# A change to a kernel

A Trainium2 kernel in raw Bass. Each change is traced through the code before it is run; then its result is given, and at the end why.

## The inputs

From the reference program:

~~~python
kernel_name = 'mk_recurrent_d2_jaxref_r8_8caf19'
~~~

The reference program's inputs, by name, type and shape:

~~~text
L0_attn_x: float32 [16, 256, 128]
L0_attn_W_w: float32 [384, 128]
L0_attn_W_b: float32 [384]
L0_attn_proj_w: float32 [128, 128]
L0_attn_proj_b: float32 [128]
L0_attn_ln_g: float32 [128]
L0_attn_ln_b: float32 [128]
L0_attn_rpb: float32 [511, 16]
L0_ffn_gate_W: float32 [128, 8]
L0_ffn_gate_b: float32 [8]
L0_ffn_W1: float32 [8, 128, 512]
L0_ffn_b1: float32 [8, 512]
L0_ffn_W2: float32 [8, 512, 128]
L0_ffn_b2: float32 [8, 128]
L1_attn_W_Q: float32 [128, 128]
L1_attn_W_K: float32 [128, 128]
L1_attn_W_V: float32 [128, 128]
L1_ffn_Wr: float32 [128, 8]
L1_ffn_rb: float32 [8]
L1_ffn_W1: float32 [8, 128, 256]
L1_ffn_W2: float32 [8, 256, 128]
L1_ffn_W3: float32 [8, 128, 256]
L1_ffn_Ws1: float32 [128, 256]
L1_ffn_Ws2: float32 [256, 128]
L1_ffn_Ws3: float32 [128, 256]
~~~

## The kernel

This version passes the check below. Parts that the changes do not touch are left out, as marked.

~~~python
from contextlib import ExitStack
import numpy as np
import concourse.bass as bass
from concourse import mybir
F32 = mybir.dt.float32
BF16 = mybir.dt.bfloat16
I32 = mybir.dt.int32
ALU = mybir.AluOpType
ACT = mybir.ActivationFunctionType
X = mybir.AxisListType.X
P = 128
B, S = 16, 256
NT = B * S // P
GT = 4
NG = NT // GT
H, HD = 16, 8
E = 8
F0 = 512
F1 = 256
SLOTS = 256
SHARED = B * S // SLOTS
ROUTED0 = (B * S + E * (SLOTS - 1)) // SLOTS
ROUTED1 = (2 * B * S + E * (SLOTS - 1)) // SLOTS
# ... lines 24 to 26 left out
XROW = P + 16
WCOLS1 = 6 * P
FIRST = 13
TOPS = 4
OF_DVE1 = tuple(range(6, B))
GATES = (0, 3, 1, 4, 2, 5, 6, 7)
LN_EPS = 1e-5
BIG = 1e30
# ... lines 35 to 41 stand in the diff
class Sems:
    before = None
    def __init__(self, nc, _):
        self.nc, self.stack, self.all = nc, ExitStack(), []
        self.old, Sems.before = Sems.before, self
    def __call__(self, name):
        self.all.append(self.stack.enter_context(self.nc.semaphore(name)))
        return self.all[-1]
# ... lines 50 to 57 left out
class Bias:
    def __init__(self, nc, ctx):
        self.q = ctx.enter_context(nc.sbuf_tensor("bias_q", [P, H, S], F32))
def build_constants(nc, R, D, bias):
    with ExitStack() as ctx:
# ... lines 63 to 66 left out
        bias_in, stats_ok, mv_ok = sem("c_bias_in"), sem("c_stats_ok"), sem("c_mv_ok")
        eps_ok, rstd_ok = sem("c_eps_ok"), sem("c_rstd_ok")
# ... lines 69 to 72 left out
        loads = [(R.gate_w[0][:], D["gate_W"]), (R.gate_w[1][:], D["Wr"]),
                 (R.gb[:], bass.AP(tensor=D["gate_b"].tensor, offset=0, ap=[[0, P], [1, E]])),
                 (R.rb[:], bass.AP(tensor=D["rb"].tensor, offset=0, ap=[[0, P], [1, E]])),
                 (R.w_qkv[:], D["w_qkv"]), (R.b_qk[:], D["b_qk"]),
                 (R.b_v[:], D["b_v"]), (R.w_proj[:], D["w_proj"]),
                 (R.b_proj[:], bass.AP(tensor=D["b_proj"].tensor, offset=0, ap=[[0, P], [1, P]])),
                 (R.ln_g[:], bass.AP(tensor=D["ln_g"].tensor, offset=0, ap=[[0, P], [1, P]])),
                 (R.ln_b[:], bass.AP(tensor=D["ln_b"].tensor, offset=0, ap=[[0, P], [1, P]])),
                 (R.w_x1[:], D["w_x1"])]
        @block.sync
        def _(sp):
# ... lines 84 to 87 left out
            sp.dma_start(bias.q[:], D["rpb_rows"]).then_inc(bias_in, 16)
# ... lines 89 to 91 left out
        def _(pool):
            pool.memset(R.blank[:], 0.0).then_inc(flags, 1)
            pool.memset(R.xn[:, :, P:XROW], 0.0).then_inc(flags, 1)
# ... lines 95 to 117 left out
        def _(dve):
            dve.memset(R.zero32[:], 0.0)
            dve.wait_ge(x_in, 16)
            with dve.Fori(0, NG) as g:
                for k in range(GT):
                    dve.bn_stats(stats[:, bass.ds(GT * g + k, 1), :], R.x[:, GT * g + k, :]).then_inc(stats_ok, 1)
            dve.wait_ge(stats_ok, NT)
            for t in range(NT):
                dve.bn_aggr(R.mean_var[:, t, :], stats[:, t, :]).then_inc(mv_ok, 1)
            dve.wait_ge(loaded, 16 * len(loads))
            dve.tensor_copy(bv_wide[:], R.b_v[:].to_broadcast([P, P])).then_inc(bv_wide_ok, 1)
# ... lines 129 to 134 left out
def wait_if(eng, sem, value):
    if not isinstance(value, int) or value > 0:
        eng.wait_ge(sem, value)
# ... lines 138 to 141 left out
def row_rstd(pool, R, mv_ok, eps_ok, rstd_ok):
    pool.wait_ge(mv_ok, NT)
    pool.tensor_tensor(R.var_eps[:], R.mean_var[:, :, 1], R.eps[:].to_broadcast([P, NT]), ALU.add).then_inc(eps_ok, 1)
    pool.wait_ge(eps_ok, 1)
    pool.tensor_tensor(R.rstd[:], R.var_eps[:], R.neg_half[:].to_broadcast([P, NT]), ALU.pow).then_inc(rstd_ok, 1)
def layer_norm_gate(nc, R, D, bias):
    tag = "n0_"
    with ExitStack() as ctx:
        sem = Sems(nc, ctx)
        ctx.callback(sem.done)
        def sb(name, shape, dt=F32):
            return ctx.enter_context(nc.sbuf_tensor(tag + name, shape, dt))
        xn = [sb(f"xn{u}", [P, GT, P]) for u in range(2)]
        xt = [sb(f"xt{u}", [P, GT * P]) for u in range(2)]
# ... lines 156 to 158 left out
        turned, xt_ok = sem.pair(tag + "turned"), sem.pair(tag + "xt_ok")
# ... lines 160 to 164 left out
        def _(sp):
            sem.clear_old(sp)
            def pair(sp, j):
                for u in range(2):
# ... lines 169 to 172 left out
                    sp.dma_start(R.xt[:, bass.ds(GT * P * g, GT * P)], xt[u][:]).then_inc(xt_kept[u], 16)
# ... lines 174 to 178 left out
        def _(dve):
            def centre(dve, j):
                for u in range(2):
                    wait_if(dve, turned[u], j)
                    wait_if(dve, xn_kept[u], 16 * j)
                    for k in range(GT):
                        t = GT * (2 * j + u) + k
                        dve.tensor_scalar(xn[u][:, k, :], R.x[:, t, :], R.mean_var[:, t, 0:1],
                                          R.rstd[:, bass.ds(t, 1)], ALU.subtract, ALU.mult).then_inc(xn_ok[u], 1)
# ... lines 188 to 212 left out
        def _(pe):
            def turn(pe, j):
                for u in range(2):
# ... lines 216 to 219 left out
                    mm.then_inc(turned[u], 1)
# ... lines 221 to 233 left out
        def _(act):
            def pair(act, j):
                for u in range(2):
                    wait_if(act, turned[u], j + 1)
                    wait_if(act, gated[u], j)
                    wait_if(act, xt_kept[u], 16 * j)
                    act.activation(xt[u][:], pt[u][:], ACT.Copy).then_inc(xt_ok[u], 1)
            pairs_of_groups(act, pair)
def route(nc, R, D, layer, f):
# ... lines 243 to 245 left out
    with ExitStack() as ctx:
        sem = Sems(nc, ctx)
        ctx.callback(sem.done)
        def sb(name, shape, dt=F32):
            return ctx.enter_context(nc.sbuf_tensor(tag + name, shape, dt))
# ... lines 251 to 258 left out
        tiles, last, start = sb("tiles", [P, E]), sb("last", [P, E]), sb("start", [P, E])
        before = sb("before", [P, ROUTED1, E])
# ... lines 261 to 265 left out
        zeroed = sem(tag + "zeroed")
        if layer == 1:
# ... lines 268 to 272 left out
            down_ok, y_ok = sem(tag + "down_ok"), sem(tag + "y_ok")
# ... lines 274 to 325 left out
        def _(sp):
            sem.clear_old(sp)
            if layer == 0:
                sp.wait_ge(zeroed, blank_slots(sp, R, D["slots0"], ROUTED0, zeroed))
        @block.gpsimd
        def _(pool):
# ... lines 332 to 336 left out
            else:
                for i in range(SHARED0):
# ... lines 339 to 341 left out
                    pool.tensor_tensor(hid[u][:], lin[u][:], pre[u][:], ALU.mult).then_inc(hid_ok, 1)
        @block.scalar
        def _(act):
            def read_up(i):
# ... lines 346 to 349 left out
                act.activation(lin[u][:], ph[u][0][:], ACT.Copy).then_inc(read_ok, 1)
            def read_y(i):
                act.wait_ge(down_ok, i + 1)
                act.activation(f.shared[:, 2 * i:2 * i + 2, :], py[i % 2][:, 0:2 * P].rearrange("p (k d) -> p k d", k=2),
                               ACT.Copy).then_inc(y_ok, 1)
# ... lines 355 to 361 left out
        def _(pe):
# ... lines 363 to 369 left out
            def down(i):
                u = i % 2
                wait_if(pe, y_ok, i - 1)
                pe.wait_ge(hid_ok, i + 1)
                for k in range(2):
                    for c in range(2):
                        at = c * SLOTS + k * P
# ... lines 377 to 394 left out
def blank_slots(eng, R, slots, tiles, done):
    n = 4
    for i in range(0, tiles, n):
        m = (min(i + n, tiles) - i) * SLOTS // P
        eng.dma_start(slots[i * SLOTS:i * SLOTS + m * P, 0:P].rearrange("(n p) d -> p n d", p=P),
                      R.blank[:].unsqueeze(1).to_broadcast([P, m, P])).then_inc(done, 16)
    return 16 * -(-tiles // n)
# ... lines 402 to 405 left out
def experts0(nc, R, D):
    tag = "e0_"
    tiles, ahead, C = ROUTED0, AHEAD[0], F0 // P
    with ExitStack() as ctx:
        sem = Sems(nc, ctx)
        ctx.callback(sem.done)
        def sb(name, shape, n=2, dt=F32):
            return [ctx.enter_context(nc.sbuf_tensor(f"{tag}{name}{u}", shape, dt)) for u in range(n)]
# ... lines 414 to 424 left out
        py = [ctx.enter_context(nc.psum_tensor(f"{tag}py{u}", [P, 512], F32)) for u in range(2)]
        in_ok = [sem(f"{tag}in_ok{r}") for r in range(ahead)]
        stored = [sem(f"{tag}stored{r}") for r in range(ahead)]
        turned, x_ok, up_ok, pre_ok = sem(tag + "turned"), sem(tag + "x_ok"), sem(tag + "up_ok"), sem(tag + "pre_ok")
        hid_ok, down_ok, y_ok = sem(tag + "hid_ok"), sem(tag + "down_ok"), sem(tag + "y_ok")
# ... lines 430 to 432 left out
        def over_tiles(eng, do, until=rounds, begin=0):
            at = begin
            if begin == 0:
                for r in range(ahead):
                    do(eng, 0, r)
                at = 1
# ... lines 439 to 449 left out
        def load(sp, j, r):
# ... lines 451 to 456 left out
            sp.dma_start(b_down[r][:], D["b2"][bass.ds(e, 1), :].to_broadcast([P, P])).then_inc(in_ok[r], 16)
        @block.sync
        def _(sp):
# ... lines 460 to 463 left out
            def tile(sp, j, r):
                i = ahead * j + r
                sp.wait_ge(y_ok, i + 1)
# ... lines 467 to 473 left out
        def turn(pe, j, r):
# ... lines 475 to 479 left out
            mm.then_inc(turned, 1)
# ... lines 481 to 490 left out
        def down(pe, j, r):
            i, u = ahead * j + r, r % 2
            wait_if(pe, y_ok, i - 1)
# ... lines 494 to 511 left out
        def x_copy(act, j, r):
            j, r, i = ring(j, r)
            act.wait_ge(turned, i + 1)
            wait_if(act, up_ok, 2 * (i - 1))
            act.activation(x_t[r % 2][:], pt[:, 0:SLOTS], ACT.Copy).then_inc(x_ok, 1)
# ... lines 517 to 535 left out
        def vector_up(dve, j, r):
# ... lines 537 to 539 left out
            for n in range(2):
                dve.wait_ge(up_ok, 2 * i + n + 1)
                wait_if(dve, hid_ok, 2 * (i - 1))
                dve.tensor_tensor(pre[u][:, 2 * n:2 * n + 2, :], ph[u][n][:],
                                  w[r][:, b_up + 2 * n:b_up + 2 * n + 2].unsqueeze(2).to_broadcast([P, 2, SLOTS]),
                                  ALU.add).then_inc(pre_ok, 1)
        def vector_down(dve, j, r):
# ... lines 547 to 550 left out
            dve.tensor_tensor(y_out[r][:], got, b_down[r][:].unsqueeze(1).to_broadcast([P, 2, P]), ALU.add
                              ).then_inc(y_ok, 1)
# ... lines 553 to 560 left out
def combine0(nc, R, D, f):
# ... lines 562 to 564 left out
    with ExitStack() as ctx:
# ... lines 566 to 568 left out
        def sb(name):
            return [ctx.enter_context(nc.sbuf_tensor(f"{tag}{name}{r}", [P, P], F32)) for r in range(ring)]
# ... lines 571 to 575 left out
        stats_ok, mv_ok = sem(tag + "stats_ok"), sem(tag + "mv_ok")
        eps_ok, rstd_ok = sem(tag + "eps_ok"), sem(tag + "rstd_ok")
        xn_ok, turned, xt_ok = sem(tag + "xn_ok"), sem(tag + "turned"), sem(tag + "xt_ok")
# ... lines 579 to 581 left out
        def _(pool):
            def inverse_std(o):
                tiles = slice(octet * o, octet * (o + 1))
                pool.wait_ge(mv_ok, octet * (o + 1))
                pool.tensor_tensor(R.var_eps[:, tiles], R.mean_var[:, tiles, 1], R.eps[:].to_broadcast([P, octet]),
                                   ALU.add).then_inc(eps_ok, 1)
                pool.wait_ge(eps_ok, o + 1)
                pool.tensor_tensor(R.rstd[:, tiles], R.var_eps[:, tiles], R.neg_half[:].to_broadcast([P, octet]),
                                   ALU.pow).then_inc(rstd_ok, 1)
# ... lines 591 to 608 left out
        def _(act):
            def copy_xt(g):
                act.wait_ge(turned, g + 1)
                act.activation(R.xt[:, GT * P * g:GT * P * (g + 1)], pt[g % 2][:], ACT.Copy).then_inc(xt_ok, 1)
# ... lines 613 to 625 left out
        def _(pe):
            def turn(g):
# ... lines 628 to 632 left out
                mm.then_inc(turned, 1)
            def router(g):
# ... lines 635 to 637 left out
                for k in range(GT):
                    t = GT * g + k
                    mm = pe.matmul(pg[g % 2][:, k * E:(k + 1) * E], R.xt[:, t * P:(t + 1) * P], R.gate_w[1][:],
# ... lines 641 to 648 left out
        def _(dve):
            def add(t):
# ... lines 651 to 654 left out
                dve.tensor_tensor(prod[r][:], R.s[:, t, :], gate[r][:], ALU.mult).then_inc(prod_ok, 1)
# ... lines 656 to 658 left out
                dve.tensor_tensor(R.x[:, t, :], R.x[:, t, :], prod[r][:], ALU.add).then_inc(x_ok, 1)
                if t:
                    aggregate(t - 1)
            def statistics(t):
                dve.wait_ge(x_ok, t + 1)
                dve.bn_stats(stats[:, t, :], R.x[:, t, :]).then_inc(stats_ok, 1)
            def aggregate(t):
                dve.wait_ge(stats_ok, t + 1)
                dve.bn_aggr(R.mean_var[:, t, :], stats[:, t, :]).then_inc(mv_ok, 1)
            def centre(t):
                dve.wait_ge(rstd_ok, t // octet + 1)
                dve.tensor_scalar(R.xn[:, t, 0:P], R.x[:, t, :], R.mean_var[:, t, 0:1], R.rstd[:, t:t + 1],
                                  ALU.subtract, ALU.mult).then_inc(xn_ok, 1)
            def logits(g):
                dve.wait_ge(gated, g + 1)
                dve.tensor_scalar(R.logits[:, GT * g:GT * (g + 1), :],
                                  pg[g % 2][:, 0:GT * E].rearrange("p (k e) -> p k e", e=E), SCALE1, None, ALU.mult
                                  ).then_inc(logits_ok, 1)
            for t in range(NT + behind):
                if t < NT:
                    add(t)
                if t == NT - 1:
                    statistics(t)
                    aggregate(t)
                if t >= behind:
                    centre(t - behind)
                    if (t - behind) % GT == GT - 1 and t - behind >= 2 * GT:
                        logits((t - behind) // GT - 2)
            logits(NG - 2)
# ... lines 688 to 695 stand in the diff
        def sb(name, shape, dt=F32):
            return ctx.enter_context(nc.sbuf_tensor(tag + name, shape, dt))
        def ps(name):
            return ctx.enter_context(nc.psum_tensor(tag + name, [P, 512], F32))
        part = [sb(f"part{u}", [P, PARTS, 2 * S], BF16) for u in range(2)]
        qst = [sb(f"qst{u}", [KROWS, H, S], BF16) for u in range(2)]
        kst = [sb(f"kst{u}", [KROWS, H, S], BF16) for u in range(2)]
        va = [sb(f"va{u}", [P, 2, 2, 2, QUAD, 32]) for u in range(2)]
        low = [sb(f"low{r}", [P, QUAD, P]) for r in range(args)]
        high = [sb(f"high{r}", [P, QUAD, S]) for r in range(args)]
        top = [sb(f"top{r}", [P, 2, QUAD]) for r in range(args)]
        prob = [[sb(f"prob{u}{x}", [P, S + P]) for x in range(QUAD)] for u in range(2)]
        o_raw, o_n, o_t = sb("o_raw", [P, 2, S]), sb("o_n", [P, 2, P]), sb("o_t", [P, S])
        rden = sb("rden", [P, 2 * H])
# ... lines 710 to 723 stand in the diff
        y = p_misc[:, S:2 * S].rearrange("p (t d) -> p t d", t=2)
        def at_parts(b, k, f):
            return ((b % 2 * 2 + k) * 2 + f) * PARTS * P // 2 * S
        def spill(sp, b):
            u = b % 2
            sp.wait_ge(s["part3"], b + 1)
            for f in range(2):
                wait_if(sp, stacked[u][f], 64 * (b // 2))
# ... lines 732 to 736 left out
        def stack(sp, b, f):
            u = b % 2
            wait_if(sp, s["scored"], H * (b - 2) + HALF * (f + 1))
            sp.wait_ge(spilled[u][f], 32 * (b // 2 + 1))
            heads = slice(HALF * f, HALF * (f + 1))
            src = bass.AP(tensor=D["parts"].tensor, offset=at_parts(b, 1, f),
                          ap=[[0, PARTS], [HALF * S, PARTS * HD], [1, HALF * S]])
            sp.dma_start(kst[u][:, heads, :], src).then_inc(stacked[u][f], 16)
            for i in range(PARTS):
                src = bass.AP(tensor=D["parts"].tensor, offset=at_parts(b, 0, f) + i * P // 2 * S,
# ... lines 747 to 752 stand in the diff
            for b in range(B):
# ... lines 754 to 775 stand in the diff
            b, h = m // quads, QUAD * (m % quads) + x
# ... lines 777 to 797 stand in the diff
            pe.transpose(bank[:, S:S + P], high[r][:, x, P:S], R.ident[:]).then_inc(s["turned"], 1)
# ... lines 799 to 806 stand in the diff
                    pe.wait_ge(s["ones_ok"], 4)
                wait_if(pe, s["o_raw_ok"], b)
            def early(x, start, stop):
                return pe.matmul(p_o[32 * x:32 * (x + 1), S * i2:S * (i2 + 1)], va[b % 2][:, 0, i1, i2, x, :],
                                 prob[m % 2][x][:, 0:S], start=start, stop=stop)
            def late(x):
                return pe.matmul(p_o[32 * x:32 * (x + 1), S * i2 + P:S * (i2 + 1)], va[b % 2][:, 1, i1, i2, x, :],
                                 prob[m % 2][x][:, S:S + P], start=False, stop=False)
            if i1 == 0:
                for x in range(QUAD):
                    early(x, True, False)
            for x in range(QUAD):
                mm = late(x)
            if i1 == 1:
                for x in range(QUAD):
                    mm = early(x, False, True)
# ... lines 823 to 829 stand in the diff
                    mm = pe.transpose(p_misc[:, at:at + P], o_raw[:, i2, q * P:(q + 1) * P], R.ident[:])
            mm.then_inc(s["o_turned"], 1)
        def turn_on(pe, b):
            pe.wait_ge(s["on_ok"], b + 1)
            for q in range(2):
                mm = pe.transpose(p_misc[:, q * P:(q + 1) * P], o_n[:, q, :], R.ident[:])
            mm.then_inc(s["on_turned"], 1)
        def project_o(pe, b):
            pe.wait_ge(s["o_t_ok"], b + 1)
            for q in range(2):
                mm = pe.matmul(p_misc[:, S + q * P:S + (q + 1) * P], o_t[:, q * P:(q + 1) * P], R.w_proj[:],
                               start=True, stop=True)
            mm.then_inc(s["projected"], 1)
        @block.tensor
        def _(pe):
            for b in range(3):
                project(pe, b)
                if b == 0:
                    values(pe, 0)
            for m in range(2):
                for x in range(QUAD):
                    score(pe, m, x)
            for n in range(last + 8):
                b, g = divmod(n, quads)
                for x in range(QUAD):
                    if n + 2 < last:
# ... lines 856 to 865 stand in the diff
                    turn_on(pe, b - 1)
                if g == 3 and 0 <= b - 1 < B:
                    project_o(pe, b - 1)
                if 1 <= n <= last:
                    weigh(pe, n - 1)
        def first_part(act, b):
            act.wait_ge(s["qk_mm"], b + 1)
            for f in range(2):
                wait_if(act, spilled[b % 2][f], 32 * (b // 2))
            for k in range(2):
                act.activation(part[b % 2][:, 0, k * S:(k + 1) * S], p_qk[:, k * S:(k + 1) * S], ACT.Identity,
                               bias=R.b_qk[:, k:k + 1]).then_inc(s["part1"], 1)
        def second_part(act, b):
            act.wait_ge(s["rest_ok"], 2 * (b + 1))
            act.activation(part[b % 2][:, 1, :], p_qk[:], ACT.Copy).then_inc(s["part2"], 1)
        def read_v(act, b):
            act.wait_ge(s["v_mm"], b + 1)
            wait_if(act, s["weighed"], quads * (b - 1))
            if b < 2:
                act.wait_ge(s["ones_ok"], 4)
            for k in range(2):
# ... lines 887 to 893 stand in the diff
            act.wait_ge(s["max_ok"], 2 * (QUAD * m + x + 1))
# ... lines 895 to 910 stand in the diff
            act.activation(o_raw[:].rearrange("p i q -> p (i q)"), p_o[:], ACT.Copy).then_inc(s["o_raw_ok"], 1)
        def copy_ot(act, b):
            act.wait_ge(s["on_turned"], b + 1)
            wait_if(act, s["projected"], b)
            act.activation(o_t[:], p_misc[:, 0:S], ACT.Copy).then_inc(s["o_t_ok"], 1)
        @block.scalar
        def _(act):
            for b in range(3):
                first_part(act, b)
# ... lines 920 to 947 stand in the diff
                                         ).then_inc(s["rest_ok"], 1)
        def third_part(dve, b):
            dve.wait_ge(s["part2"], b + 1)
            dve.tensor_tensor(part[b % 2][:, 2, :], p_qk[:], part[b % 2][:, 1, :], ALU.subtract
                              ).then_inc(s["part3"], 1)
        def row_max(dve, m, x):
            h, r = QUAD * (m % quads) + x, m % args
            n = QUAD * m + x
            if x == 0:
# ... lines 957 to 963 stand in the diff
            dve.wait_ge(s["o_turned"], b + 1)
            got = p_misc[:].rearrange("p (n c) -> p n c", c=2 * HD)
            dve.reciprocal(rden[:].unsqueeze(2), got[:, :, HD:HD + 1]).then_inc(s["rden_ok"], 1)
            dve.wait_ge(s["rden_ok"], b + 1)
            wait_if(dve, s["on_turned"], b)
            dve.tensor_tensor(o_n[:].rearrange("p q (n d) -> p (q n) d", d=HD), got[:, :, 0:HD],
                              rden[:].unsqueeze(2).to_broadcast([P, 2 * H, HD]), ALU.mult).then_inc(s["on_ok"], 1)
# ... lines 971 to 976 stand in the diff
        def aggregate(dve, b):
            dve.wait_ge(s["stats_ok"], 2 * (b + 1))
# ... lines 979 to 994 stand in the diff
                    row_max(dve, m, x)
# ... lines 996 to 1036 stand in the diff
                pool.memset(va[u][:], 0.0).then_inc(s["zeros_ok"], 1)
            pool.wait_ge(s["zeros_ok"], 2)
            for u in range(2):
                for k in range(2):
                    whole = va[u][:, k, :, :, :, :]
                    ones = bass.AP(tensor=whole.tensor, offset=whole.offset + HD,
                                   ap=[whole.ap[0], [2 * QUAD * 32 + 2 * HD, 2], [32, 2 * QUAD]])
                    pool.memset(ones, 1.0).then_inc(s["ones_ok"], 1)
            pool.memset(tails[:], 0.0).then_inc(s["tails_ok"], 1)
# ... lines 1046 to 1057 stand in the diff
    tag = "h1_"
    tiles, ahead, C = ROUTED1, AHEAD[1], F1 // P
    with ExitStack() as ctx:
        sem = Sems(nc, ctx)
        ctx.callback(sem.done)
        def sb(name, shape, n=None, dt=F32):
            if n is None:
                return ctx.enter_context(nc.sbuf_tensor(tag + name, shape, dt))
            return [ctx.enter_context(nc.sbuf_tensor(f"{tag}{name}{u}", shape, dt)) for u in range(n)]
        w = sb("w", [P, WCOLS1], ahead)
        x_in = sb("x_in", [P, 2, XROW], ahead)
        y_out = sb("y_out", [P, 2, P], ahead)
        x_t = sb("x_t", [P, SLOTS], 2)
        hid, pre = sb("hid", [P, C, SLOTS], 2), sb("pre", [P, C, SLOTS], 2)
# ... lines 1072 to 1074 left out
        prob, decayed = sb("prob", [P, 2, S]), sb("decayed", [P, 2, S])
        prob_t = sb("prob_t", [P, 2, S], 2)
        top = sb("top", [P, 2, GT, P], TOPS)
        hit, best = sb("hit", [P, NT, E]), sb("best", [P, NT])
        top_logit = sb("top_logit", [P, NT], 2)
        bank = [ctx.enter_context(nc.psum_tensor(f"{tag}k{n}", [P, 512], F32)) for n in range(8)]
        pt, ph, py = bank[0], [[bank[1], bank[2]], [bank[3], bank[4]]], [bank[5], bank[6]]
        p_v, p_a, p_b, p_s, p_p, p_o = bank[0], bank[1], bank[2], bank[3:5], bank[5:7], bank[7]
        s = {n: sem(tag + n) for n in (
            "sh_up", "sh_pre", "sh_hid", "sh_down", "sh_y",
            "turned", "x_ok", "up_ok", "pre_ok", "hid_ok", "down_ok", "y_ok",
            "steps", "diff_ok", "exps", "renamed",
            "qk_mm", "along_ok", "across_ok", "qk_ok", "v_mm", "v_ok", "scored", "max_ok", "prob_ok",
            "decayed_ok", "p_turned", "p_turned_ok", "summed", "rden_ok", "s_ok",
# ... lines 1089 to 1095 left out
        own = range(SHARED0, SHARED)
        n_own = len(own)
        first, rest = range(0, FIRST), range(FIRST, B)
# ... lines 1099 to 1103 left out
        def load_x(sp, i):
            r = i % ahead
            wait_if(sp, sent[r], 32 * (i // ahead))
            sp.dma_start(x_in[r][:], D["slots1"][SLOTS * i:SLOTS * (i + 1), :].rearrange("(t p) d -> p t d", p=P)
                         ).then_inc(x_ready[r], 16)
        def load_top(sp, g):
            r = g % TOPS
            wait_if(sp, s["mixed"], GT * (g - TOPS + 1))
            for n in range(2):
                at = n * B * S + GT * P * g
# ... lines 1114 to 1119 left out
        def _(sp):
# ... lines 1121 to 1136 left out
            for b in range(B):
                if b in OF_DVE1:
                    sp.wait_ge(s["dve_x"], 1 + OF_DVE1.index(b))
# ... lines 1140 to 1144 left out
        def _(pool):
# ... lines 1146 to 1148 left out
            def send_out(i):
                r = i % ahead
                pool.wait_ge(s["y_ok"], i + 1)
# ... lines 1152 to 1155 left out
            def decay_it(b):
                pool.wait_ge(s["prob_ok"], 2 * (b + 1))
                wait_if(pool, s["p_turned"], b)
                pool.tensor_tensor(decayed[:], prob[:], f.decay[:], ALU.mult).then_inc(s["decayed_ok"], 1)
            def gated(b):
                g, of = b // 2, slice(2 * b, 2 * b + 2)
                pool.wait_ge(s["gate_ok"], GATES.index(g) + 1)
                pool.wait_ge(s["s_ok"], 2 * (b + 1))
# ... lines 1164 to 1166 left out
                pool.tensor_tensor(R.x[:, of, :], R.x[:, of, :], R.s[:, of, :], ALU.add).then_inc(s["pool_x"], 1)
            halves = [range(0, NT // 2), range(NT // 2, NT)]
            def pace(n):
                if 2 <= n < 2 * n_own and n % 2 == 0:
                    pool.wait_ge(s["sh_down"], n // 2)
                if n >= 2 * n_own and (n - 2 * n_own) % 3 == 0:
                    pool.wait_ge(s["scored"], min((n - 2 * n_own) // 3 + 1, FIRST))
# ... lines 1174 to 1207 left out
        def turn(pe, i):
# ... lines 1209 to 1211 left out
            if i == 0:
                pe.wait_ge(s["v_ok"], FIRST)
            for k in range(2):
                mm = pe.transpose(pt[:, k * P:(k + 1) * P], x_in[r][:, k, 0:P], R.ident[:])
            mm.then_inc(s["turned"], 1)
        def up(pe, i):
# ... lines 1218 to 1223 left out
            if i == 1:
                pe.wait_ge(s["prob_ok"], 2 * FIRST)
# ... lines 1226 to 1229 left out
        def down(pe, i):
            r, u = i % ahead, i % 2
            wait_if(pe, s["y_ok"], i - 1)
# ... lines 1233 to 1252 left out
        def values(pe, b):
            wait_if(pe, s["v_ok"], b)
            if b == FIRST:
                pe.wait_ge(s["x_ok"], tiles)
            for k in range(2):
                at = S * b + k * P
                mm = pe.matmul(p_v[:, k * P:(k + 1) * P], R.xt[:, at:at + P], R.w_x1[:, 4 * P:5 * P],
                               start=True, stop=True)
            mm.then_inc(s["v_mm"], 1)
        def score(pe, b):
            u = b % 2
            pe.wait_ge(s["qk_ok"], b + 1)
            wait_if(pe, s["prob_ok"], 2 * (b - 1))
# ... lines 1266 to 1270 left out
            mm.then_inc(s["scored"], 1)
        def turn_p(pe, b):
# ... lines 1273 to 1277 left out
            if b == FIRST:
                pe.wait_ge(s["y_ok"], tiles)
# ... lines 1280 to 1284 left out
        def weigh(pe, b):
            u = b % 2
            pe.wait_ge(s["p_turned_ok"], b + 1)
            pe.wait_ge(s["v_ok"], b + 1)
            wait_if(pe, s["s_ok"], 2 * b)
# ... lines 1290 to 1335 left out
        def x_copy(act, i):
            act.wait_ge(s["turned"], i + 1)
            wait_if(act, s["up_ok"], i - 1)
            act.activation(x_t[i % 2][:], pt[:, 0:SLOTS], ACT.Copy).then_inc(s["x_ok"], 1)
# ... lines 1340 to 1344 left out
        def read_v(act, b):
            u = b % 2
            act.wait_ge(s["v_mm"], b + 1)
            wait_if(act, s["summed"], b - 1)
            act.activation(v[u][:].rearrange("p t d -> p (t d)"), p_v[:, 0:S], ACT.Copy).then_inc(s["v_ok"], 1)
        def exponent(act, b):
            act.wait_ge(s["max_ok"], b + 1)
            wait_if(act, s["decayed_ok"], b)
            wait_if(act, s["rden_ok"], b)
            for k in range(2):
                act.activation(prob[:, k, :], p_s[b % 2][:, k * S:(k + 1) * S], ACT.Exp, bias=neg_max[:, k:k + 1],
                               accum_out=total[:, k:k + 1]).then_inc(s["prob_ok"], 1)
# ... lines 1357 to 1362 left out
        def out(act, b):
            act.wait_ge(s["summed"], b + 1)
            act.wait_ge(s["rden_ok"], b + 1)
            for k in range(2):
                act.activation(R.s[:, 2 * b + k, :], p_o[:, k * P:(k + 1) * P], ACT.Copy,
                               scale=rden[b % 2][:, k:k + 1]).then_inc(s["s_ok"], 1)
        def gate_all(act):
            act.wait_ge(s["mixed"], NT)
            for g in GATES:
                of = slice(GT * g, GT * (g + 1))
                act.activation(f.shared[:, of, :], f.shared[:, of, :], ACT.Silu).then_inc(s["gate_ok"], 1)
# ... lines 1374 to 1387 left out
        def _(act):
            for i in own:
                sh_gate(act, i)
            for n in range(2):
                act.wait_ge(s["diff_ok"], n + 1)
                act.activation(R.weight[n][:], top_logit[n][:], ACT.Exp).then_inc(s["exps"], 1)
# ... lines 1394 to 1404 left out
        def sh_mult(dve, i):
# ... lines 1406 to 1408 left out
            dve.tensor_tensor(hid[u][:].rearrange("p c s -> p (c s)"), ph[u][0][:],
                              pre[u][:].rearrange("p c s -> p (c s)"), ALU.mult).then_inc(s["sh_hid"], 1)
# ... lines 1411 to 1415 left out
        def mult(dve, i):
# ... lines 1417 to 1421 left out
            dve.tensor_tensor(hid[u][:].rearrange("p c s -> p (c s)"), ph[u][0][:],
                              pre[u][:].rearrange("p c s -> p (c s)"), ALU.mult).then_inc(s["hid_ok"], 1)
        def read_y(dve, i):
# ... lines 1425 to 1427 left out
            dve.tensor_copy(y_out[r][:], py[u][:, 0:2 * P].rearrange("p (k d) -> p k d", k=2)
                            ).then_inc(s["y_ok"], 1)
        def rotate(dve, b):
            dve.wait_ge(s["qk_mm"], b + 1)
            wait_if(dve, s["qk_ok"], b)
            dve.tensor_tensor(along[:], p_a[:], f.cos_sin[:, 0, :], ALU.mult).then_inc(s["along_ok"], 1)
            dve.tensor_tensor(across[:], p_b[:], f.cos_sin[:, 1, :], ALU.mult).then_inc(s["across_ok"], 1)
        def add_across(dve, b):
            dve.wait_ge(s["across_ok"], b + 1)
            wait_if(dve, s["scored"], b - 1)
# ... lines 1438 to 1502 left out
        def _(dve):
# ... lines 1504 to 1519 left out
            for n, b in enumerate(OF_DVE1):
                of = slice(2 * b, 2 * b + 2)
# ... lines 1522 to 1529 left out
        def sb(name, shape):
            return ctx.enter_context(nc.sbuf_tensor("f_" + name, shape, F32))
# ... lines 1532 to 1538 left out
        self.scattered, self.zeroed = sem("scattered"), sem("zeroed")
        self.arrived = [sem(f"arrived{r}") for r in range(8)]
        def sb(name, shape, dt=F32):
            return ctx.enter_context(nc.sbuf_tensor("k_" + name, shape, dt))
        self.x, self.xn, self.s = sb("x", [P, NT, P]), sb("xn", [P, NT, XROW]), sb("s", [P, NT, P])
        self.xt = sb("xt", [P, B * S])
        self.gate_w = [sb(f"gate_w{n}", [P, E]) for n in range(2)]
        self.gb, self.rb = sb("gb", [P, E]), sb("rb", [P, E])
        self.w_qkv, self.b_qk, self.b_v = sb("w_qkv", [P, 3 * P]), sb("b_qk", [P, 2]), sb("b_v", [P, 1])
        self.w_proj, self.b_proj = sb("w_proj", [P, P]), sb("b_proj", [P, P])
        self.ln_g, self.ln_b = sb("ln_g", [P, P]), sb("ln_b", [P, P])
# ... lines 1550 to 1554 left out
        self.blank = sb("blank", [P, P])
        self.mean_var, self.var_eps, self.rstd = sb("mean_var", [P, NT, 2]), sb("var_eps", [P, NT]), sb("rstd", [P, NT])
# ... lines 1557 to 1563 left out
def build(nc, D):
    D["slots0"] = nc.dram_tensor("slots0", [ROUTED0 * SLOTS, P], F32, kind="Internal").ap()
    D["slots1"] = nc.dram_tensor("slots1", [ROUTED1 * SLOTS, XROW], F32, kind="Internal").ap()
    D["slots_out"] = nc.dram_tensor("slots_out", [ROUTED0 * SLOTS, P], F32, kind="Internal").ap()
    D["tok1"] = nc.dram_tensor("tok1", [(2 * B + ROUTED1) * S, P], F32, kind="Internal").ap()
    D["parts"] = nc.dram_tensor("parts", [2 * PARTS * 2 * P, S], BF16, kind="Internal").ap()
    Sems.before = None
    with ExitStack() as ctx:
        R = Resident(nc, ctx)
        with ExitStack() as first:
            bias = Bias(nc, first)
# ... lines 1575 to 1583 left out
def xpos_tables():
    f = np.float32
    scale_vec = (np.arange(0, P, 2, dtype=f) + f(0.4 * P)) / f(1.4 * P)
    scale = scale_vec[None, :] ** (np.arange(S, dtype=f) / f(512.0))[:, None]
# ... lines 1588 to 1595 left out
def kernel(**inputs):
# ... lines 1597 to 1632 left out
    D = {k: nc.dram_tensor("in_" + k, v.shape, mybir.dt.from_np(v.dtype), kind="ExternalInput").ap()
         for k, v in arrays.items()}
    D["out"] = nc.dram_tensor("out_0", (B * S, P), F32, kind="ExternalOutput").ap()
# ... lines 1636 to 1639 left out
~~~

## The check

Each version is built for the chip and then run in the instruction-level simulator with its race detector on. The run must end, and the outputs must be finite and agree with the reference within bounds. A version can fail by a data race, a semaphore race, a deadlock, NaN or inf, wrong values, a read of memory that it has not written, or a refusal by the build. The simulator fills memory that was never written with NaN and refuses most reads of bytes that still belong to an earlier tile. The race detector takes semaphore waits and drains, with what follows from them, as order. Queue order serves between TensorE's matmuls and transposes, except in the row-tile case below; on another engine it does not order a compute instruction's write after an earlier compute instruction's read, whatever the distance. It also counts as data races, when nothing orders them, two engines on one PSUM bank and 32-partition quadrant, reads included; two matmuls from different row tiles of one tiling mode into one bank and quadrant; and two Pool instructions in which different Q7 cores both read or both write the same 16 partitions, the cores being counted from each operand's start partition. A wait on an engine's compute instruction covers its earlier compute instructions. Most reads of SBUF or PSUM bytes last written under another tensor's name are refused, padding included.

## Change 1, to the kernel above

~~~diff
--- before.py
+++ after.py
@@ -35,7 +35,7 @@
 PARTS = 3
 KROWS = PARTS * PARTS * HD
 QUAD = 4
-OF_DVE = 8
+EXP_FIRST = (3,)
 HALF = H // 2
 SCALE0 = -float(1.0 / np.sqrt(np.float32(P)))
 SCALE1 = 1.0 / float(np.sqrt(P))
@@ -688,8 +688,9 @@
             logits(NG - 1)
 def attention0(nc, R, D, bias):
     tag = "a0_"
-    quads, args = H // QUAD, 3
+    quads, args, banks = H // QUAD, 3, 3
     last = B * quads
+    subtracted = QUAD - len(EXP_FIRST)
     with ExitStack() as ctx:
         sem = Sems(nc, ctx)
         ctx.callback(sem.done)
@@ -710,14 +711,14 @@
         stats, mean_var = sb("stats", [P, 2, 6]), sb("mean_var", [P, 2, 2])
         tails = sb("tails", [P, 2 * ROUTED1, XROW - P])
         var_eps, rstd = sb("var_eps", [P, 2]), sb("rstd", [P, 2])
-        yn, yg = sb("yn", [P, 2, P]), sb("yg", [P, 2, P])
-        p_qk, p_misc, p_v, p_o = ps("p_qk"), ps("p_misc"), ps("p_v"), ps("p_o")
-        p_s = [ps(f"p_s{r}") for r in range(2)]
+        yg = sb("yg", [P, 2, P])
+        p_qk, p_misc, p_o = ps("p_qk"), ps("p_misc"), ps("p_o")
+        p_s = [ps(f"p_s{r}") for r in range(banks)]
         p_t = [ps(f"p_t{r}") for r in range(2)]
         s = {n: sem(tag + n) for n in (
             "zeros_ok", "ones_ok", "tails_ok", "qk_mm", "part1", "part2", "part3", "rest_ok", "v_mm", "v_ok", "scored", "max_ok",
-            "exp_ok", "turned", "act_prob_ok", "dve_prob_ok", "weighed", "o_raw_ok", "o_turned", "rden_ok", "on_ok", "on_turned",
-            "o_t_ok", "projected", "y_ok", "stats_ok", "mv_ok", "eps_ok", "rstd_ok", "yn_ok", "yg_ok", "s_ok")}
+            "low_ok", "exp_ok", "turned", "prob_ok", "weighed", "o_raw_ok", "o_turned", "rden_ok", "on_ok", "on_turned",
+            "o_t_ok", "projected", "y_ok", "stats_ok", "mv_ok", "eps_ok", "rstd_ok", "yg_ok", "s_ok")}
         spilled = [[sem(f"{tag}spilled{u}{f}") for f in range(2)] for u in range(2)]
         stacked = [[sem(f"{tag}stacked{u}{f}") for f in range(2)] for u in range(2)]
         block = ctx.enter_context(nc.Block())
@@ -747,6 +748,12 @@
                               ap=[[0, PARTS], [HALF * S, HD], [1, HALF * S]])
                 sp.dma_start(qst[u][PARTS * HD * i:PARTS * HD * (i + 1), heads, :], src
                              ).then_inc(stacked[u][f], 16)
+        def blank_piece(sp, n):
+            rows = ROUTED1 * SLOTS // P
+            of = range(n * rows // (B - 2), (n + 1) * rows // (B - 2))
+            to = D["slots1"][P * of[0]:P * (of[-1] + 1), :].rearrange("(n p) d -> p n d", p=P)
+            sp.dma_start(to[:, :, 0:P], R.blank[:].unsqueeze(1).to_broadcast([P, len(of), P])).then_inc(R.zeroed, 16)
+            sp.dma_start(to[:, :, P:XROW], tails[:, of[0]:of[-1] + 1, :]).then_inc(R.zeroed, 16)
         @block.sync
         def _(sp):
             sem.clear_old(sp)
@@ -754,22 +761,26 @@
                 spill(sp, b)
                 stack(sp, b, 0)
                 stack(sp, b, 1)
-                if b == 3:
-                    blank = blank_slots(sp, R, D["slots1"], ROUTED1, R.zeroed)
+                if b == 2:
                     sp.wait_ge(s["tails_ok"], 2)
-                    sp.dma_start(D["slots1"][:, P:XROW].rearrange("(n p) d -> p n d", p=P), tails[:]
-                                 ).then_inc(R.zeroed, 16)
-            sp.wait_ge(R.zeroed, blank + 16)
+                if b >= 2:
+                    blank_piece(sp, b - 2)
+            sp.wait_ge(R.zeroed, 16 * 2 * (B - 2))
         def project(pe, b):
             wait_if(pe, s["part3"], b)
+            if b >= 3:
+                pe.wait_ge(s["v_ok"], 2 * (b - 1))
             pe.matmul(p_qk[:, 0:S], R.w_qkv[:, 0:P], R.xt[:, S * b:S * (b + 1)], start=True, stop=True)
             pe.matmul(p_qk[:, S:2 * S], R.w_qkv[:, P:2 * P], R.xt[:, S * b:S * (b + 1)], start=True, stop=True
                       ).then_inc(s["qk_mm"], 1)
+        def values_in(b):
+            return p_qk if b else p_o
         def values(pe, b):
-            wait_if(pe, s["v_ok"], 2 * b)
+            if b:
+                pe.wait_ge(s["part3"], min(b + 2, B))
             for k in range(2):
                 at = S * b + k * P
-                mm = pe.matmul(p_v[:, k * P:(k + 1) * P], R.xt[:, at:at + P], R.w_qkv[:, 2 * P:3 * P],
+                mm = pe.matmul(values_in(b)[:, k * P:(k + 1) * P], R.xt[:, at:at + P], R.w_qkv[:, 2 * P:3 * P],
                                start=True, stop=True)
             mm.then_inc(s["v_mm"], 1)
         def score(pe, m, x):
@@ -777,21 +788,17 @@
             n = H * b + h
             if h % HALF == 0:
                 pe.wait_ge(stacked[b % 2][h // HALF], 64 * (b // 2 + 1))
-            wait_if(pe, s["max_ok"], 2 * (n - 1))
+            wait_if(pe, s["max_ok"], 2 * (n - banks + 1))
             q, k = qst[b % 2][:, h, :], kst[b % 2][:, h, :]
-            pe.matmul(p_s[n % 2][:, 0:S], q[:, P:S], k, start=True, stop=True)
-            pe.matmul(p_s[n % 2][:, S:S + P], q[:, 0:P], k[:, 0:P], start=True, stop=True).then_inc(s["scored"], 1)
-        def copied_by(n):
-            return "dve" if n % OF_DVE == OF_DVE - 1 else "act"
-        def wait_copied(eng, n):
-            who = copied_by(n)
-            of_dve = n // OF_DVE
-            eng.wait_ge(s[who + "_prob_ok"], of_dve + 1 if who == "dve" else n + 1 - of_dve)
+            pe.matmul(p_s[n % banks][:, 0:S], q[:, P:S], k, start=True, stop=True)
+            pe.matmul(p_s[n % banks][:, S:S + P], q[:, 0:P], k[:, 0:P], start=True, stop=True).then_inc(s["scored"], 1)
         def turn(pe, m, x):
             n = QUAD * m + x
-            pe.wait_ge(s["exp_ok"], 2 * (n + 1))
-            if n >= 2:
-                wait_copied(pe, n - 2)
+            if x in EXP_FIRST:
+                pe.wait_ge(s["exp_ok"], 2 * (len(EXP_FIRST) * m + EXP_FIRST.index(x) + 1))
+            else:
+                pe.wait_ge(s["low_ok"], 2 * (m + 1))
+            wait_if(pe, s["prob_ok"], n - 1)
             r, bank = m % args, p_t[n % 2]
             pe.transpose(bank[:, 0:P], low[r][:, x, :], R.ident[:])
             pe.transpose(bank[:, P:S], high[r][:, x, 0:P], R.ident[:])
@@ -799,8 +806,7 @@
         def weigh(pe, m):
             b, g = divmod(m, quads)
             i2, i1 = divmod(g, 2)
-            for x in range(QUAD):
-                wait_copied(pe, QUAD * m + x)
+            pe.wait_ge(s["prob_ok"], QUAD * (m + 1))
             if g == 0:
                 pe.wait_ge(s["v_ok"], 2 * (b + 1))
                 if b < 2:
@@ -823,7 +829,7 @@
             mm.then_inc(s["weighed"], 1)
         def turn_o(pe, b):
             pe.wait_ge(s["o_raw_ok"], b + 1)
-            wait_if(pe, s["yn_ok"], 2 * b)
+            wait_if(pe, s["yg_ok"], 2 * b)
             for q in range(2):
                 for i2 in range(2):
                     at = (2 * q + i2) * P
@@ -856,10 +862,10 @@
                         score(pe, n + 2, x)
                     if n < last:
                         turn(pe, n, x)
+                if g == 1 and b + 1 < B:
+                    values(pe, b + 1)
                 if g == 2 and 3 <= b + 3 < B:
                     project(pe, b + 3)
-                if g == 3 and b + 1 < B:
-                    values(pe, b + 1)
                 if g == 1 and 0 <= b - 1 < B:
                     turn_o(pe, b - 1)
                 if g == 2 and 0 <= b - 1 < B:
@@ -887,7 +893,8 @@
                 whole = va[b % 2][:, k, :, :, :, :]
                 own = bass.AP(tensor=whole.tensor, offset=whole.offset,
                               ap=[whole.ap[0], [2 * QUAD * 32 + 2 * HD, 2], [32, 2 * QUAD], [1, HD]])
-                act.activation(own, p_v[:, k * P:(k + 1) * P].rearrange("p (i m d) -> p i m d", i=2, d=HD), ACT.Copy
+                act.activation(own, values_in(b)[:, k * P:(k + 1) * P].rearrange("p (i m d) -> p i m d", i=2, d=HD),
+                               ACT.Copy
                                ).then_inc(s["v_ok"], 1)
         def exponent(act, m, x):
             r = m % args
@@ -895,16 +902,15 @@
             for t, arg in ((1, high[r]), (0, low[r])):
                 act.activation(arg[:, x, :], arg[:, x, :], ACT.Exp, bias=top[r][:, t, x:x + 1], scale=-1.0
                                ).then_inc(s["exp_ok"], 1)
-        def copy_prob(eng, m, x, who):
+        def numerator(act, m, x):
             n = QUAD * m + x
-            if copied_by(n) != who:
-                return
-            eng.wait_ge(s["turned"], n + 1)
-            wait_if(eng, s["weighed"], m - 1)
-            if who == "act":
-                eng.activation(prob[m % 2][x][:], p_t[n % 2][:, 0:S + P], ACT.Copy).then_inc(s["act_prob_ok"], 1)
+            act.wait_ge(s["turned"], n + 1)
+            wait_if(act, s["weighed"], m - 1)
+            if x in EXP_FIRST:
+                act.activation(prob[m % 2][x][:], p_t[n % 2][:, 0:S + P], ACT.Copy).then_inc(s["prob_ok"], 1)
             else:
-                eng.tensor_copy(prob[m % 2][x][:], p_t[n % 2][:, 0:S + P]).then_inc(s["dve_prob_ok"], 1)
+                act.activation(prob[m % 2][x][:], p_t[n % 2][:, 0:S + P], ACT.Exp, scale=-1.0
+                               ).then_inc(s["prob_ok"], 1)
         def copy_o(act, b):
             act.wait_ge(s["weighed"], quads * (b + 1))
             wait_if(act, s["o_turned"], b)
@@ -920,28 +926,28 @@
                 second_part(act, b)
                 if b == 0:
                     read_v(act, 0)
-            for x in range(QUAD):
+            for x in EXP_FIRST:
                 exponent(act, 0, x)
             for n in range(last + 8):
                 b, g = divmod(n, quads)
                 for x in range(QUAD):
-                    if n + 1 < last:
-                        exponent(act, n + 1, x)
                     if n < last:
-                        copy_prob(act, n, x, "act")
-                    if x == 0 and g == 0 and b > 0 and b < B:
-                        read_v(act, b)
+                        numerator(act, n, x)
+                    if n + 1 < last and x + 2 - QUAD in range(len(EXP_FIRST)):
+                        exponent(act, n + 1, EXP_FIRST[x + 2 - QUAD])
+                    if x == 0 and g == 2 and b + 1 < B:
+                        read_v(act, b + 1)
                     if x == 0 and g == 1 and 0 <= b - 1 < B:
                         copy_o(act, b - 1)
                     if x == 0 and g == 3 and 0 <= b - 1 < B:
                         copy_ot(act, b - 1)
-                    if x == 0 and g == 3 and b + 3 < B:
+                    if x == 1 and g == 3 and b + 3 < B:
                         first_part(act, b + 3)
                     if x == 1 and g == 0 and 3 <= b + 2 < B:
                         second_part(act, b + 2)
-        def rest(dve, b):
-            dve.wait_ge(s["part1"], 2 * (b + 1))
-            for k in range(2):
+        def rest(dve, b, of):
+            for k in of:
+                dve.wait_ge(s["part1"], 2 * b + k + 1)
                 cols = slice(k * S, (k + 1) * S)
                 dve.scalar_tensor_tensor(out=p_qk[:, cols], in0=p_qk[:, cols], scalar=R.b_qk[:, k:k + 1],
                                          in1=part[b % 2][:, 0, cols], op0=ALU.add, op1=ALU.subtract
@@ -957,7 +963,7 @@
                 wait_if(dve, s["turned"], QUAD * (m - args + 1))
             dve.wait_ge(s["scored"], n + 1)
             for t, cols, at, out in ((1, slice(0, S), slice(0, S), high[r]), (0, slice(S, S + P), slice(P, S), low[r])):
-                dve.tensor_tensor_reduce(out=out[:, x, :], in0=p_s[n % 2][:, cols], in1=bias.q[:, h, at],
+                dve.tensor_tensor_reduce(out=out[:, x, :], in0=p_s[n % banks][:, cols], in1=bias.q[:, h, at],
                                          scale=1.0, scalar=3.0e38, op0=ALU.add, op1=ALU.min,
                                          accum_out=top[r][:, t, x:x + 1]).then_inc(s["max_ok"], 1)
         def normalise(dve, b):
@@ -971,6 +977,7 @@
         def residual(dve, b):
             dve.wait_ge(s["projected"], b + 1)
             dve.tensor_tensor(y, y, R.s[:, 2 * b:2 * b + 2, :], ALU.add).then_inc(s["y_ok"], 1)
+        def measure(dve, b):
             dve.wait_ge(s["y_ok"], b + 1)
             for k in range(2):
                 dve.bn_stats(stats[:, k, :], y[:, k, :]).then_inc(s["stats_ok"], 1)
@@ -979,16 +986,20 @@
             wait_if(dve, s["eps_ok"], b)
             for k in range(2):
                 dve.bn_aggr(mean_var[:, k, :], stats[:, k, :]).then_inc(s["mv_ok"], 1)
-        def centre(dve, b):
+        def centre(dve, b, k):
+            dve.wait_ge(s["mv_ok"], 2 * (b + 1))
+            wait_if(dve, s["s_ok"], 2 * b)
+            dve.scalar_tensor_tensor(out=yg[:, k, :], in0=y[:, k, :], scalar=mean_var[:, k, 0:1], in1=R.ln_g[:],
+                                     op0=ALU.subtract, op1=ALU.mult).then_inc(s["yg_ok"], 1)
+        def affine(dve, b, k):
+            dve.wait_ge(s["yg_ok"], 2 * b + k + 1)
             dve.wait_ge(s["rstd_ok"], b + 1)
-            wait_if(dve, s["yg_ok"], b)
-            for k in range(2):
-                dve.tensor_scalar(yn[:, k, :], y[:, k, :], mean_var[:, k, 0:1], rstd[:, k:k + 1],
-                                  ALU.subtract, ALU.mult).then_inc(s["yn_ok"], 1)
+            dve.scalar_tensor_tensor(out=R.s[:, 2 * b + k, :], in0=yg[:, k, :], scalar=rstd[:, k:k + 1], in1=R.ln_b[:],
+                                     op0=ALU.mult, op1=ALU.add).then_inc(s["s_ok"], 1)
         @block.vector
         def _(dve):
             for b in range(2):
-                rest(dve, b)
+                rest(dve, b, (0, 1))
                 third_part(dve, b)
             for m in range(2):
                 for x in range(QUAD):
@@ -996,41 +1007,43 @@
             for n in range(last + 8):
                 b, g = divmod(n, quads)
                 if n == 0:
-                    rest(dve, 2)
+                    rest(dve, 2, (0, 1))
                     third_part(dve, 2)
                 for x in range(QUAD):
                     if n + 2 < last:
                         row_max(dve, n + 2, x)
-                    if n < last:
-                        copy_prob(dve, n, x, "dve")
-                    if x == 0 and g == 2 and 0 <= b - 1 < B:
+                    if 0 <= b - 2 < B:
+                        if (g, x) == (0, 0):
+                            residual(dve, b - 2)
+                        if (g, x) == (0, 1):
+                            measure(dve, b - 2)
+                        if (g, x) == (0, 2):
+                            aggregate(dve, b - 2)
+                        if (g, x) in ((1, 0), (1, 1)):
+                            centre(dve, b - 2, x)
+                        if (g, x) in ((1, 2), (1, 3)):
+                            affine(dve, b - 2, x - 2)
+                    if (g, x) == (2, 0) and 0 <= b - 1 < B:
                         normalise(dve, b - 1)
-                    if x == 0 and g == 0 and 0 <= b - 2 < B:
-                        residual(dve, b - 2)
-                    if x == 1 and g == 0 and 0 <= b - 2 < B:
-                        aggregate(dve, b - 2)
-                    if x == 0 and g == 1 and 0 <= b - 2 < B:
-                        centre(dve, b - 2)
-                    if x == 2 and g == 3 and b + 3 < B:
-                        rest(dve, b + 3)
-                    if x == 3 and g == 0 and 3 <= b + 2 < B:
+                    if (g, x) in ((3, 2), (3, 3)) and b + 3 < B:
+                        rest(dve, b + 3, (x - 2,))
+                    if (g, x) == (0, 3) and 3 <= b + 2 < B:
                         third_part(dve, b + 2)
+        def subtract_max(pool, m):
+            r = m % args
+            pool.wait_ge(s["max_ok"], 2 * (QUAD * m + subtracted))
+            for t, arg, w in ((1, high[r], S), (0, low[r], P)):
+                pool.tensor_tensor(arg[:, 0:subtracted, :], arg[:, 0:subtracted, :],
+                                   top[r][:, t, 0:subtracted].unsqueeze(2).to_broadcast([P, subtracted, w]),
+                                   ALU.subtract).then_inc(s["low_ok"], 1)
         def inverse_std(pool, b):
             pool.wait_ge(s["mv_ok"], 2 * (b + 1))
             pool.tensor_tensor(var_eps[:], mean_var[:, :, 1], R.eps[:].to_broadcast([P, 2]), ALU.add
                                ).then_inc(s["eps_ok"], 1)
             pool.wait_ge(s["eps_ok"], b + 1)
-            wait_if(pool, s["yn_ok"], 2 * b)
+            wait_if(pool, s["s_ok"], 2 * b)
             pool.tensor_tensor(rstd[:], var_eps[:], R.neg_half[:].to_broadcast([P, 2]), ALU.pow
                                ).then_inc(s["rstd_ok"], 1)
-        def affine(pool, b):
-            pool.wait_ge(s["yn_ok"], 2 * (b + 1))
-            wait_if(pool, s["s_ok"], b)
-            pool.tensor_tensor(yg[:], yn[:], R.ln_g[:].unsqueeze(1).to_broadcast([P, 2, P]), ALU.mult
-                               ).then_inc(s["yg_ok"], 1)
-            pool.wait_ge(s["yg_ok"], b + 1)
-            pool.tensor_tensor(R.s[:, 2 * b:2 * b + 2, :], yg[:], R.ln_b[:].unsqueeze(1).to_broadcast([P, 2, P]),
-                               ALU.add).then_inc(s["s_ok"], 1)
         @block.gpsimd
         def _(pool):
             for u in range(2):
@@ -1046,12 +1059,14 @@
             pool.wait_ge(s["tails_ok"], 1)
             pool.iota(tails[:, :, 0:1].bitcast(I32), [[P, 2 * ROUTED1], [0, 1]], base=2 * B * S, channel_multiplier=1
                       ).then_inc(s["tails_ok"], 1)
+            for m in range(2):
+                subtract_max(pool, m)
             for n in range(last + 8):
                 b, g = divmod(n, quads)
+                if n + 2 < last:
+                    subtract_max(pool, n + 2)
                 if g == 0 and 0 <= b - 2 < B:
                     inverse_std(pool, b - 2)
-                if g == 1 and 0 <= b - 2 < B:
-                    affine(pool, b - 2)
                 if g % 2 == 1 and b < B:
                     scatter(pool, R, D, (2 * b + g // 2,))
 def second_half(nc, R, D, f):
~~~

### Trace

1. The hunks, in order.
 - Constants: `OF_DVE` goes, `EXP_FIRST = (3,)` comes.
 - Header: `banks = 3`, `subtracted = 3`.
 - Buffers: `yn` and `p_v` go, `p_s` has three banks, `act_prob_ok`/`dve_prob_ok` become `prob_ok`, `low_ok` is new, `yn_ok` goes.
 - SP: `blank_piece` spreads the blanking of `slots1` over batches 2 to 15 (`R.zeroed`).
 - PE: `project` waits for `v_ok`; `values` writes `p_o` (b = 0) or `p_qk`; `score` uses `n % banks`; `turn` waits for `exp_ok` or `low_ok`, and for `prob_ok`; `weigh` and `turn_o` change waits; `values` moves to g == 1.
 - ACT: `read_v` from `values_in(b)`, `numerator` replaces `copy_prob`, `exponent` only for x = 3, `first_part` at x == 1.
 - DVE: `rest` takes `of` and waits per half; `residual` is split; `centre` and `affine` use `yg`, `R.s`.
 - Pool: `subtract_max` is new, `affine` leaves.

2. PSUM count: `p_qk`, `p_misc`, `p_o`, three `p_s` and two `p_t` make 8 banks of 2 KiB, which is exactly what the Trainium skill (PSUM) gives. It fits. SBUF loses `yn`, 1 KiB per partition.

3. `blank_piece`: `ROUTED1` = (8192 + 2040)//256 = 39, so `rows` = 78. With 14 pieces, n = 0 covers range(0, 5), n = 7 covers range(39, 44), n = 13 covers range(72, 78). They tile 0 to 77 with no overlap. The 28 transfers add 448, and `sp.wait_ge(R.zeroed, 16 * 2 * (B - 2))` is 448. The `tails` read follows `tails_ok` 2. The count agrees.

4. Does `score` overwrite a live `p_s` bank? For n the wait is `max_ok` 2(n − 2), so row n − 3, the last user of bank n % 3, has both reductions done. For n = 3 the value is 2, for n = 100 it is 196. Closed by that wait.

5. `subtract_max` and the ring of three. For m = 0 Pool waits for `max_ok` 6, that is heads 0, 1, 2, and rewrites columns 0:3 of `high[0]` and `low[0]` in place. ACT's exponent touches column 3 only. `turn` waits `low_ok` 2(m + 1), or for x = 3 `exp_ok` 2(m + 1), since `len(EXP_FIRST)` is 1. DVE reuses slot r for m = 3 after `turned` 4, which covers PE, and through PE's waits Pool and ACT. The operands are SBUF fp32, legal for Pool. Arithmetic: `exp(-(arg - min))` equals the old `exp(min - arg)`, and arguments of about 1e30 stay finite through the transpose. It closes.

6. `numerator`: bank `p_t[n % 2]` is rewritten after `prob_ok` n − 1, meaning n − 2 was read. `prob[m % 2][x]` is rewritten after `weighed` m − 1, so m − 2 is finished. `weigh(m)` waits 4(m + 1). All `prob_ok` increments now come from ACT in order. Closed.

7. `values` in `p_qk`. At b = 0, g = 1, `values(1)` waits `part3` 3, and `third_part(2)` runs on DVE at n = 0. At b = 5, `values(6)` waits 8, given by `third_part(7)` at (0, 3) of b = 5. At b = 14 it waits min(17, 16) = 16, given at b = 13. `project(b + 3)` at g == 2 waits `v_ok` 2(b + 2), given by `read_v(b + 1)` on ACT at g == 2, x == 0. That comes on ACT behind the numerator of (n, 0), which needs the turn of (n, 0), and waits for `values(b + 1)` from g == 1, both already issued. ACT's `first_part(b + 3)` follows at g == 3. No cycle appears. `values(0)` in `p_o` is read before `weigh(0)`, which waits `v_ok` 2.

8. The per-half wait in `rest`. ACT issues, for b = 0:
 `act.activation(part[b % 2][:, 0, k * S:(k + 1) * S], p_qk[:, k * S:(k + 1) * S], ACT.Identity, ...).then_inc(s["part1"], 1)` for k = 0, then k = 1.
 The old DVE code waited `part1` 2(b + 1) = 2 before touching the bank. The new code does `dve.wait_ge(s["part1"], 2 * b + k + 1)`, which is 1 for k = 0, then `scalar_tensor_tensor(out=p_qk[:, cols], in0=p_qk[:, cols], ...)` on columns 0:256.
 Is ACT's second activation, which reads `p_qk` columns 256:512, ordered with that? `part1` = 1 marks only the first activation. ACT has no wait between its two, so the second starts right after the first, while DVE starts on the same signal.
 `p_qk` is [P, 512] fp32, which is 2 KiB and one bank, and both accesses span all four quadrants. The Trainium skill (PSUM) says two engines on one bank and 32-partition quadrant collide even at disjoint columns. The check names it a data race.

9. Can something else order the pair? For b = 0 and 1, `rest(dve, b, (0, 1))` is called directly, with the first DVE wait being `part1` 2b + 1. At b = 0 nothing else precedes it. Other DVE waits come later (`part2`, `scored`). In the main loop, `rest(b + 3, (0,))` sits at (3, 2), and before it `row_max` waits on `scored`, which says nothing about ACT's second half. ACT issues `first_part(b + 3)` at g == 3, x == 1, about the same time. The pair at b = 0 is unordered whatever the timing.

10. The remaining DVE tail. `centre` writes `yg[:, k]` after `s_ok` 2b, `affine` reads it after `yg_ok` 2b + k + 1 and `rstd_ok` b + 1. `inverse_std` rewrites `rstd` after `s_ok` 2b. `turn_o(b)` waits `yg_ok` 2b, so y of batch b − 1 was read. DVE's `aggregate` at (0, 2) feeds Pool's `inverse_std`, and `affine` comes at (1, 2). Pool's `subtract_max(n + 2)` needs only `row_max` at x ≤ 2 of the same trip. No deadlock is seen.

11. Weighing: new space, ring, numerator and tail accesses close by their waits. The one that stays open is DVE on `p_qk` after `part1` = 2b + 1 against ACT's second `first_part` read of the same bank, from the very first batch and with no order between them. The forecast is a data race through a PSUM bank conflict.

Verdict before the run: it fails with a data race (chance of passing: 4 in 100).

### Result

The version failed with a data race.

~~~text
PsumBankConflict: PSUM bank conflict (core 0): DVE READ(a0_p_qk) and the earlier Activation READ(a0_p_qk) both use PSUM bank 0, partitions 0-31, and nothing orders them: the earlier instruction is Activation instruction #10 and engine DVE is only synchronized with Activation instructions through #9.
Prior Instruction I-4087 : ACT Activation out=[dt.bfloat16@a0_part0_set+256:[[1536, 128], [1, 256]]] in=[dt.float32@a0_p_qk_set+256:[[512, 128], [1, 256]], dt.float32@k_b_qk_set+1:[[2, 128], [1, 1]], 1, 0] func=ActivationFunctionType.Identity  update:S[a0_part1]++1
Current Instruction I-5306 : DVE TensorScalarPtr wait:S[a0_part1]>=1 out=[dt.float32@a0_p_qk_set:[[512, 128], [1, 256]]] in=[dt.float32@a0_p_qk_set:[[512, 128], [1, 256]], dt.float32@k_b_qk_set:[[2, 128], [1, 1]], dt.bfloat16@a0_part0_set:[[1536, 128], [1, 256]]] op0=AluOpType.add reverse0=False op1=AluOpType.subtract reverse1=False apply_transpose=False is_tensor_scalar_addr=False is_scalar_tensor_tensor=True is_tensor_tensor_scan=False negate_second_output=False  update:S[a0_rest_ok]++1
~~~

## Trying a fix

Steps 8 and 9 found this fault: Activation instruction #10 (I-4087) is the second half of `first_part(0)`, and I-5306 waits only `a0_part1` >= 1, which covers Activation through #9. The repair must make both halves of `rest` wait for 2(b + 1).

~~~diff
--- before.py
+++ after.py
@@ -948,5 +948,5 @@
         def rest(dve, b, of):
             for k in of:
-                dve.wait_ge(s["part1"], 2 * b + k + 1)
+                dve.wait_ge(s["part1"], 2 * (b + 1))
                 cols = slice(k * S, (k + 1) * S)
                 dve.scalar_tensor_tensor(out=p_qk[:, cols], in0=p_qk[:, cols], scalar=R.b_qk[:, k:k + 1],
~~~

Both ACT reads of `p_qk` now precede the first DVE access, while `rest` stays split over two steps. The count 2(b + 1) is reached by `first_part(b)`, which waits only for `qk_mm` and `spilled`, so no new cycle appears. The other shared banks, `p_misc`, `p_o`, `p_s` and `p_t`, close by their waits. The left-out lines and a second fault hidden by the first remain the risk, judged small. Chance of passing: 87 in 100.

The patched version passed the check.

The run confirms that the waits as patched leave no race, deadlock or wrong value in the check; the patched version was not run on a chip. The patch cures the fault. For k = 1 the value is unchanged, since 2 * b + k + 1 was already 2(b + 1); only the k = 0 wait rises. It gives up the start of DVE's first half during ACT's second activation, and keeps `rest` split over two steps. No other printed place needs mending.

## Why change 1 failed

The deciding rule is that two engines may not use one PSUM bank and quadrant unordered, reads included. It is in the check and in the Trainium skill (PSUM), which measures ScalarE and VectorE reads colliding on trn2 at disjoint columns too, with wrong data and status 1004, so a chip is exposed whenever the two overlap (not run). Before the change, one wait for 2(b + 1) ahead of the loop protected these lines.

The trace in hindsight. The forecast before the change was right, and by the true cause. Steps 8 and 9 decided it, and both hold. The recount agrees: 78 rows in 14 pieces, 448 on `R.zeroed`, eight PSUM banks, `part3` 16 for the last `values`. The pass of the patched version, which differs from the failing one only in this wait, settles in the simulator the questions of steps 4 to 7 and 10 about the three-bank ring, `subtract_max`, `values` in `p_qk` and deadlock.

To carry over. When one wait for several increments is split into a wait per slice of a PSUM tensor, check whether the slices share a bank: the later increments may belong to another engine's accesses to that same bank and quadrant.
